# A change to a kernel

A Trainium2 kernel in raw Bass. Each change is traced through the code before it is run; then its result is given, and at the end why.

## The inputs

The reference program's inputs, by name, type and shape:

~~~text
x: float32 [12500, 128]
src: int32 [200000]
dst: int32 [200000]
edge_attr_4: float32 [200000, 4]
edge_weight: float32 [200000]
node_vec1: float32 [12500, 1]
L0_gnn_sc_ws: float32 [32, 32]
L0_gnn_sc_wv: float32 [32, 32]
L0_gnn_lin1_ws: float32 [32, 32]
L0_gnn_lin1_wv: float32 [32, 32]
L0_gnn_fc_w1: float32 [8, 64]
L0_gnn_fc_w2: float32 [64, 64]
L0_gnn_fc_w3: float32 [64, 128]
L0_gnn_lin2_ws: float32 [64, 32]
L0_gnn_lin2_wv: float32 [64, 32]
L0_gnn_alpha_w: float32 [64, 1]
~~~

## The kernel

This version passes the check below. Parts that the changes do not touch are left out, as marked.

~~~python
from contextlib import ExitStack
import numpy as np
import concourse.bass as bass
from concourse import mybir
F32 = mybir.dt.float32
I32 = mybir.dt.int32
ALU = mybir.AluOpType
ACT = mybir.ActivationFunctionType
AX_X = mybir.AxisListType.X
P = 128
NODES, DIM = 12500, 128
EDGES = 200000
MUL, RBF, HID = 32, 8, 64
CUTOFF = 6.0
EPS = 1e-5
TILES = 6
GROUP = TILES * P
SLOTS = 4
QUAD = SLOTS * GROUP
ITERS = EDGES // QUAD
assert EDGES - ITERS * QUAD <= GROUP
SEGS = 16
SEG = QUAD // SEGS
UNIT = 2 * SEG
UNITS = QUAD // (2 * UNIT)
EDGES_PAD = (ITERS + 2) * QUAD
GROUPS = (ITERS + 1) * SLOTS
OFFSET = [u * GROUP for u in range(SLOTS)]
PAIRS = TILES // 2
META = 5 * TILES
HALVES = 2
NEAR = P // HALVES
HALF_GROUP = GROUP // HALVES
assert HALF_GROUP == UNIT == PAIRS * P
NO_NODE = 1 << 20
NBLK = -(-NODES // P)
NB = 4
STEPS = NBLK // NB
REST = NBLK - STEPS * NB
REST_ROWS = [min(P, NODES - (STEPS * NB + j) * P) for j in range(REST)]
MSG = 8 * MUL
assert REST == 2 and NB == 4
ALPHA, COUNT, COLS = 0, DIM + 1, DIM + 2
LAST_ROWS = 112
assert PAIRS * LAST_ROWS >= EDGES - ITERS * QUAD and EDGES - ITERS * QUAD <= HALF_GROUP
SPAN = 4 * CUTOFF
TINY = 2e-5 / SPAN
FAR = 65536.0 / SPAN
ROUND = 1.5 * 2 ** 23
TURN = float(np.nextafter(np.float32(2 * np.pi), np.float32(0)))
def at_least(eng, sem, value):
    if not isinstance(value, int) or value > 0:
        eng.wait_ge(sem, value)
def gnn_kernel(nc, x, src, dst, sh, dist, node_vec, sc_ws, sc_wv, lin1_ws, lin1_wv,
               fc_w1, fc_w2, fc_w3, lin2_ws, lin2_wv, alpha_w, out):
    lin_table = nc.dram_tensor("lin_table", [NODES, DIM], F32, kind="Internal").ap()
    near_table = nc.dram_tensor("near_table", [GROUPS * P], F32, kind="Internal").ap()
    key_table = nc.dram_tensor("key_table", [GROUPS * GROUP], F32, kind="Internal").ap()
    def node_rows(table, step):
        return table[bass.ds(step * (NB * P), NB * P), :].rearrange("(b p) d -> p b d", p=P)
    def rest_rows(table, j):
        lo = (STEPS * NB + j) * P
        return table[lo:lo + REST_ROWS[j], :]
    def group_blocks():
        return [(b, min(P, GROUPS - b * P)) for b in range(-(-GROUPS // P))]
    GB = len(group_blocks())
    def padded(b):
        return (b * P + group_blocks()[b][1]) * GROUP > EDGES
    def window_steps(b):
        return sum(8 if padded(k) else 7 for k in range(b))
    def blocks(n):
        return NB if n < STEPS else REST
    def by_unit(ap):
        return ap.rearrange("p (h j) -> p h j", h=HALVES)
    def edges(i, u):
        return bass.ds(i * QUAD + OFFSET[u], GROUP)
    with ExitStack() as top:
        def sb(name, shape, dt=F32, ctx=top):
            return ctx.enter_context(nc.sbuf_tensor(name, shape, dt))
        agg = sb("agg", [P, (NBLK + 1) * COLS])
# ... lines 81 to 85 left out
        w3 = sb("w3", [P, 2, P])
        w_sc = sb("w_sc", [P, DIM])
        w_lin2 = sb("w_lin2", [P, 2, 1 + HID])
# ... lines 89 to 107 left out
        with ExitStack() as st:
            def s1(name, shape, dt=F32):
                return sb(name, shape, dt, st)
            def sem(name):
                return st.enter_context(nc.semaphore(name))
            XB, HB, OB = 6, 3, 3
# ... lines 114 to 146 left out
            psT = st.enter_context(nc.psum_tensor("psT", [P, 2, NB * P], F32))
            psN = st.enter_context(nc.psum_tensor("psN", [P, 2, NB, DIM], F32))
            psW = st.enter_context(nc.psum_tensor("psW", [P, 512], F32))
            psA = st.enter_context(nc.psum_tensor("psA", [P, 512], F32))
# ... lines 151 to 167 left out
            AGG = (NBLK + 1) * COLS
            CLEAR_POOL = AGG * 3 // 4
            PIECES = 16
            PAIRS_1 = -(-(STEPS + 1) // 2)
            def pair_cols(m):
                return slice(2 * m * NB, min(2 * (m + 1) * NB, NBLK))
            with nc.Block() as block:
                @block.sync
                def _(sp):
                    def load_x(n):
                        if n < STEPS:
                            sp.dma_start(xq[:, n % XB], node_rows(x, n)).then_inc(x_in[n % XB], 16)
                        else:
                            for r in range(REST):
                                sp.dma_start(xq[0:REST_ROWS[r], n % XB, r], rest_rows(x, r)).then_inc(x_in[n % XB], 16)
                    def store(n):
                        sp.wait_ge(evacuated, n + 1)
                        if n < STEPS:
                            sp.dma_start(node_rows(lin_table, n), lin_out[:, n % OB]).then_inc(lin_stored[n % OB], 16)
                        else:
                            for r in range(REST):
                                sp.dma_start(rest_rows(lin_table, r), lin_out[0:REST_ROWS[r], n % OB, r]).then_inc(lin_stored[n % OB], 16)
# ... lines 190 to 207 left out
                    def load_weights(n):
                        for tile, rows in parts[len(parts) * n // STEPS:len(parts) * (n + 1) // STEPS]:
                            sp.dma_start(tile, rows).then_inc(w_edges_in, 16)
# ... lines 211 to 244 left out
                    def normalize(n):
                        pool.wait_ge(mean_ready, n + 1)
                        at_least(pool, transposed, n - 1)
                        k = blocks(n)
                        mean = mean_all[:, n * NB:n * NB + k, 0].unsqueeze(2).to_broadcast([P, k, DIM])
                        pool.tensor_tensor(h[:, n % 2, 0:k, :], xq[:, n % XB, 0:k, :], mean, ALU.subtract).then_inc(h_ready, 1)
# ... lines 251 to 270 left out
                    def sqrt(m):
                        act.wait_ge(mean_ready, min(2 * m + 2, STEPS + 1))
                        cols = pair_cols(m)
                        act.activation(std[:, cols], mean_all[:, cols, 1], ACT.Sqrt, bias=eps[:, 0:1]).then_inc(std_ready, 1)
                    def copy_hT(n):
                        if n <= STEPS:
                            act.wait_ge(transposed, n + 1)
                            if n >= HB:
                                act.wait_ge(lin_done, n - HB + 1)
                            act.activation(hT[:, n % HB, 0:blocks(n) * P], psT[:, n % 2, 0:blocks(n) * P], ACT.Relu).then_inc(hT_ready, 1)
                    def evacuate(n):
                        act.wait_ge(lin_done, n + 1)
                        act.wait_ge(scale_set, n // 2 + 1)
                        at_least(act, lin_stored[n % OB], 16 * (n // OB))
                        for k in range(blocks(n)):
                            blk = n * NB + k
                            last = act.activation(lin_out[:, n % OB, k, :], psN[:, n % 2, k, :], ACT.Copy, scale=row_scale[:, blk:blk + 1])
                        last.then_inc(evacuated, 1)
# ... lines 289 to 302 left out
                    def turn(n):
                        if n <= STEPS:
                            pe.wait_ge(h_ready, n + 1)
                            at_least(pe, hT_ready, n - 1)
                            for k in range(blocks(n)):
                                last = pe.transpose(psT[:, n % 2, k * P:(k + 1) * P], h[:, n % 2, k, :], ident[:])
                            last.then_inc(transposed, 1)
                    def product(n):
                        pe.wait_ge(hT_ready, n + 1)
                        at_least(pe, evacuated, n - 1)
                        for k in range(blocks(n)):
                            last = pe.matmul(psN[:, n % 2, k, :], hT[:, n % HB, k * P:(k + 1) * P], w_lin1[:], start=True, stop=True)
                        last.then_inc(lin_done, 1)
                    def spread_windows():
                        pe.wait_ge(filled, 3)
                        pe.wait_ge(diag_ready, GB)
                        for b, n in group_blocks():
                            last = pe.matmul(psW[:, b * P:b * P + n], ones[0:n, :], base_diag[0:n, b, 0:n], start=True, stop=True)
                        last.then_inc(spread, 1)
                        pe.wait_ge(place_step, 1)
                        pe.wait_ge(attr_ready, 2)
                        for k in range(2):
                            last = pe.matmul(psA[0:1, k * P:(k + 1) * P], widest[:, k:k + 1], ident[:], start=True, stop=True)
                        last.then_inc(span_row, 1)
                    def spread_turns():
                        pe.wait_ge(place_step, 14)
                        pe.matmul(psA[:, 2 * P:2 * P + 1], ones[0:1, :], turns_needed[:, 0:1], start=True, stop=True).then_inc(turns_spread, 1)
# ... lines 330 to 341 left out
                def _(dve):
                    def stats(n):
                        dve.wait_ge(x_in[n % XB], 16 * (n // XB + (1 if n < STEPS else REST)))
                        at_least(dve, mean_ready, n - XB + 1)
                        for k in range(blocks(n)):
                            last = dve.bn_stats(bn[:, n % XB, k, :], xq[:, n % XB, k, :])
                        last.then_inc(bn_done, 1)
                    def means(n):
                        dve.wait_ge(bn_done, n + 1)
                        for k in range(blocks(n)):
                            last = dve.bn_aggr(mean_all[:, n * NB + k, :], bn[:, n % XB, k, :])
                        last.then_inc(mean_ready, 1)
                    def factor(m):
                        dve.wait_ge(std_ready, m + 1)
                        dve.reciprocal(rstd[:, pair_cols(m)], std[:, pair_cols(m)]).then_inc(rstd_ready, 1)
                    def scale(m):
                        dve.wait_ge(rstd_ready, m + 1)
                        dve.tensor_tensor(row_scale[:, pair_cols(m)], rstd[:, pair_cols(m)], attr_lin[:, pair_cols(m)], ALU.mult).then_inc(scale_set, 1)
                    def windows(b):
# ... lines 361 to 363 left out
                        def halves(rows):
                            return rows.rearrange("p (h e) -> p h e", h=HALVES)
                        dve.tensor_reduce(near0[0:n, b, :], halves(dst_f[0:n, b, :]), AX_X, ALU.min).then_inc(win_step, 1)
                        values = dst_f[0:n, b, :]
                        if padded(b):
# ... lines 369 to 373 left out
                        dve.wait_ge(win_step, window_steps(b) + 1)
                        dve.tensor_scalar(near0[0:n, b, :], near0[0:n, b, :], float(NODES - 1), None, ALU.min).then_inc(win_step, 1)
                        dve.wait_ge(win_step, win + 3)
                        dve.tensor_tensor(near_span[0:n, b * HALVES:(b + 1) * HALVES], most[0:n, b, :], near0[0:n, b, :], ALU.subtract).then_inc(win_step, 1)
                        dve.tensor_tensor(least[0:n, b:b + 1], near0[0:n, b, 0:1], near0[0:n, b, 1:2], ALU.min).then_inc(win_step, 1)
                        dve.tensor_tensor(span[0:n, b:b + 1], most[0:n, b, 0:1], most[0:n, b, 1:2], ALU.max).then_inc(win_step, 1)
                        dve.wait_ge(win_step, win + 6)
                        dve.tensor_tensor(span[0:n, b:b + 1], span[0:n, b:b + 1], least[0:n, b:b + 1], ALU.subtract).then_inc(win_step, 1)
                        dve.tensor_scalar(base_diag[0:n, b, :], ident[0:n, :], least[0:n, b:b + 1], None, ALU.mult).then_inc(diag_ready, 1)
                    def widest_span():
                        dve.wait_ge(win_step, window_steps(GB))
                        dve.tensor_reduce(widest[:, 0:1], near_span[:], AX_X, ALU.max).then_inc(near_step, 1)
                        dve.wait_ge(near_step, 1)
                        dve.tensor_reduce(widest[:, 1:2], span[:], AX_X, ALU.max).then_inc(place_step, 1)
                        dve.memset(win_at[:], float(-P)).then_inc(place_step, 1)
# ... lines 389 to 411 left out
                    def near_turns():
                        dve.wait_ge(turns_spread, 1)
                        dve.tensor_scalar(near_end[:], psA[:, 2 * P:2 * P + 1], float(NEAR), None, ALU.mult).then_inc(place_step, 1)
                        dve.tensor_scalar(near_at[:], psA[:, 2 * P:2 * P + 1], -1.0, float(NEAR), ALU.add, ALU.mult).then_inc(place_step, 1)
                    for w in (w_lin1, w_sc_m, w1, w2, w_lin2, w3):
                        dve.memset(w[:], 0.0).then_inc(weights_zeroed, 1)
                    dve.memset(agg[:, CLEAR_POOL:], 0.0).then_inc(agg_zero, 1)
                    stats(0)
                    dve.wait_ge(iotas, 2)
# ... lines 421 to 458 left out
                    dve.tensor_scalar(w1[:], w1[:], per_harmonic[:, 0:1], float(-CUTOFF / (SPAN * np.pi)), ALU.mult, ALU.mult).then_inc(const_step, 1)
                    dve.tensor_scalar(w3[:], w3[:], float(HID ** -0.5), None, ALU.mult).then_inc(const_step, 1)
        passes = nc.values_load(passes_i[0:1, 0:1], min_val=1, max_val=-(-NODES // NEAR) * NBLK)
        with ExitStack() as st:
            def s2(name, shape, dt=F32):
                return sb(name, shape, dt, st)
            sems = []
            def sem(name):
                sems.append(st.enter_context(nc.semaphore(name)))
                return sems[-1]
# ... lines 469 to 488 left out
            frac = s2("frac", [P, 2, SEG])
            rbf = s2("rbf", [P, SEG])
            h1 = s2("h1", [P, 2, UNIT])
            h2 = s2("h2", [P, SLOTS, UNIT])
            onehot = s2("onehot", [P, 2, TILES, NEAR])
            lin_sh = s2("lin_sh", [P, TILES, 3, MUL])
            dot = s2("dot", [P, TILES, MUL])
            lin_sh0 = s2("lin_sh0", [P, 2, TILES, DIM])
            w_s = s2("w_s", [P, TILES, MUL])
            msg = s2("msg", [P, 2, TILES, MSG + 1])
            ps_skip = st.enter_context(nc.psum_tensor("ps_skip", [P, NB * P], F32))
            ps_h2 = st.enter_context(nc.psum_tensor("ps_h2", [P, 512], F32))
            ps_w = st.enter_context(nc.psum_tensor("ps_w", [P, 8 * P], F32))
            ps_mix = st.enter_context(nc.psum_tensor("ps_mix", [P, 2, 512], F32))
            ps_near, ps_sumT, ps_h1 = ps_mix[:, 0, 0:MSG + 1], ps_mix[:, 1, 0:MSG], ps_mix[:, :, 512 - SEG:]
            assert MSG + 1 + SEG <= 512
            ps_meta = st.enter_context(nc.psum_tensor("ps_meta", [P, 512], F32))
            ps_k, ps_quot = ps_meta[:, SLOTS * META:SLOTS * META + SEG], ps_meta[:, 512 - SEG:]
            assert SLOTS * META + 2 * SEG <= 512
            ps_l2 = ps_w[:, TILES * P:TILES * P + COLS]
            key_step = sem("key_step")
            key_out = [sem(f"key_out{b}") for b in range(GB)]
            src_in = [sem(f"src_in{u}") for u in range(SLOTS)]
            key_in = [sem(f"key_in{u}") for u in range(SLOTS)]
            harm_in = [sem(f"harm_in{u}") for u in range(SLOTS)]
            gathered = [sem(f"gathered{u}") for u in range(SLOTS)]
            dist_landed, far_step, blk_ready = sem("dist_landed"), sem("far_step"), sem("blk_ready")
            far_set = sem("far_set")
            square_ready, cut_ready, half_ready = sem("square_ready"), sem("cut_ready"), sem("half_ready")
            k_ready, frac_ready, sine_ready, rbf_ready = sem("k_ready"), sem("frac_ready"), sem("sine_ready"), sem("rbf_ready")
            h1_done, h1_ready, h2_done, h2_ready = sem("h1_done"), sem("h1_ready"), sem("h2_done"), sem("h2_ready")
            w_ready, w_read, msg_ready, sums_ready = sem("w_ready"), sem("w_read"), sem("msg_ready"), sem("sums_ready")
            onehot_ready, lin_sh_ready, dot_ready = sem("onehot_ready"), sem("lin_sh_ready"), sem("dot_ready")
            lin_sh0_ready, w_s_ready, o00_ready, o10_ready = (
                sem("lin_sh0_ready"), sem("w_s_ready"), sem("o00_ready"), sem("o10_ready"))
            lo_added, agg_ready, meta_ready = sem("lo_added"), sem("agg_ready"), sem("meta_ready")
            near_ready, near_copied, sumT_ready, l2_ready = sem("near_ready"), sem("near_copied"), sem("sumT_ready"), sem("l2_ready")
            near_in = [sem(f"near_in{u}") for u in range(SLOTS)]
            recip_done, quot_ready = sem("recip_done"), sem("quot_ready")
            state_step, near_step, near_out, far_ready, harm_ready = sem("state_step"), sem("near_step"), sem("near_out"), sem("far_ready"), sem("harm_ready")
            x_landed, centered, rows_turned, hT_ready, sc_done, sc_scaled, skip_ready = (
                sem("x_landed"), sem("centered"), sem("rows_turned"), sem("hT_ready"), sem("sc_done"), sem("sc_scaled"), sem("skip_ready"))
            def w_part(i):
                return ps_w[:, 0:TILES * P].rearrange("p (t w c) -> p t w c", t=TILES, c=MUL)[:, :, i, :]
            def held(i):
                return slice(0, TILES, HALVES) if isinstance(i, int) and i == ITERS else slice(0, TILES)
            def landed(i):
                return 16 * (TILES * ITERS + PAIRS) if isinstance(i, int) and i == ITERS else 16 * TILES * (i + 1)
            def ps_slot(u):
                return ps_meta[:, u * META:(u + 1) * META]
            def ps_key(u):
                return ps_slot(u)[:, 4 * TILES:]
            def harm_col(t):
                return 4 * (t % HALVES * PAIRS + t // HALVES)
            def sh_vec(u):
                harm = ps_slot(u)[:, 0:4 * TILES].rearrange("p (t m) -> p t m", m=4)
                return harm[:, :, 1:4].unsqueeze(3).to_broadcast([P, TILES, 3, MUL])
            def lin_s(u):
                return lin_g[:, u, :, 0:MUL]
            def lin_v(u):
                return lin_g[:, u, :, MUL:].rearrange("p t (m c) -> p t m c", m=3)
            REST_X = 16 * REST
            def skip_rows(i):
                return [(b, REST_ROWS[b]) for b in range(REST)] if isinstance(i, int) else [(b, P) for b in range(NB)]
            def skip_block(i, b):
                return STEPS * NB + b if isinstance(i, int) else i * NB + (b - NB)
            KEY_STEPS = HALVES
            NEAR_FIRST, NEAR_PER = GB + 3, 2
            NEAR_STEPS = [NEAR_FIRST + NEAR_PER * (b + 1) for b in range(GB)]
            def message(u):
                m = msg[:, u % 2]
                vec = m[:, :, 2 * MUL:MSG].rearrange("p t (m o c) -> p t m o c", m=3, o=2)
                return m[:, :, 0:MUL], m[:, :, MUL:2 * MUL], vec[:, :, :, 0, :], vec[:, :, :, 1, :]
            def spread_m(ap):
                return ap.unsqueeze(2).to_broadcast([P, TILES, 3, MUL])
            with nc.Fori(0, passes):
                with nc.Block() as block:
                    @block.sync
                    def _(sp):
                        def load_src(i, u):
                            sp.dma_start(by_unit(src_ix[:, u, :]), src[edges(i, u)].rearrange("(h p j) -> p h j", h=HALVES, j=PAIRS)).then_inc(src_in[u], 16)
                        def load_harm(i, u):
                            sp.dma_start(by_unit(meta[:, u, 0:4 * TILES]), sh[edges(i, u), :].rearrange("(h p j) m -> p h (j m)", h=HALVES, j=PAIRS)).then_inc(harm_in[u], 16)
                        def load_key(i, u):
                            sp.dma_start(meta[:, u, 4 * TILES:], key_table[edges(i, u)].rearrange("(p t) -> p t", t=TILES)).then_inc(key_in[u], 16)
                        def load_dist(i):
                            parts = dist[bass.ds(i * QUAD, QUAD)].rearrange("(s p c) -> p s c", p=2, c=SEG)
                            for part in range(2):
                                sp.dma_start(dist_in[part * HID:(part + 1) * HID], parts[part].unsqueeze(1).to_broadcast([SEGS // 2, RBF, SEG])).then_inc(
                                    dist_landed, 8 * 2)
                        def load_near(i, u):
                            sp.dma_start(near_at_node[:, u:u + 1], near_table[bass.ds((i * SLOTS + u) * P, P)].rearrange("(p o) -> p o", o=1)).then_inc(near_in[u], 16)
                        def load_rest():
                            for b, rows in skip_rows(0):
                                sp.dma_start(x_in[0:rows, b], rest_rows(x, b)).then_inc(x_landed, 16)
                        def load_step(n):
                            sp.dma_start(x_in[:], node_rows(x, n)).then_inc(x_landed, 16)
# ... lines 586 to 589 left out
                        def store_keys(b):
                            n = group_blocks()[b][1]
                            sp.wait_ge(near_step, NEAR_STEPS[b])
                            sp.dma_start(near_table[b * P * P:(b * P + n) * P].rearrange("(g e) -> g e", e=P), near_key[0:n, b, :]).then_inc(near_out, 16)
                            sp.wait_ge(key_step, KEY_STEPS * (b + 1))
                            sp.dma_start(key_table[b * P * GROUP:(b * P + n) * GROUP].rearrange("(g e) -> g e", e=GROUP),
                                         key_all[0:n, b % 2, :]).then_inc(key_out[b], 16)
# ... lines 597 to 609 left out
                        def body(i, share):
                            for u in range(SLOTS):
                                sp.wait_ge(gathered[u], 16 * TILES * (i + 1))
                                load_src(i + 1, u)
                                if u == 0:
                                    sp.wait_ge(quot_ready, i + 2)
                                    load_dist(i + 2)
                                sp.wait_ge(msg_ready, i * SLOTS + u + 1)
                                load_key(i + 1, u)
                                load_near(i + 1, u)
# ... lines 620 to 640 left out
                    def _(pool):
                        def gather(i, u, first=False):
                            if not first:
                                pool.wait_ge(src_in[u], 16 * i)
                                pool.wait_ge(w_s_ready, i * SLOTS + u - SLOTS + 1)
                                pool.nop(nofuse=True)
                            rows = slice(0, LAST_ROWS if isinstance(i, int) and i == ITERS else P)
                            for t in range(TILES)[held(i)]:
                                col = t % HALVES * PAIRS + t // HALVES
                                pool.indirect_dma_start(
                                    lin_g[rows, u, t, :], None, lin_table,
                                    bass.IndirectOffsetOnAxis(ap=src_ix[rows, u, col:col + 1], axis=0)).then_inc(gathered[u], 16)
                        for u in range(SLOTS):
                            gather(0, u, first=True)
# ... lines 655 to 658 left out
                        for u in range(SLOTS):
                            pool.wait_ge(gathered[u], landed(ITERS if u == 0 else ITERS - 1))
                        pool.dma_reset()
                    @block.tensor
                    def _(pe):
                        def layer1(i, k):
                            i, k = i + k // UNITS, k % UNITS
                            if k == 0:
                                pe.wait_ge(rbf_ready, i + 1)
                            at_least(pe, h1_ready, i * UNITS + k)
                            pe.nop(nofuse=True)
                            for part in range(2):
                                lo = part * HID + k // 2 * 4 * RBF
                                rows = slice(lo, lo + 4 * RBF)
                                mm = pe.matmul(ps_h1[:, part, :], w1[rows, k % 2, :], rbf[rows, :], start=True, stop=True)
                            mm.then_inc(h1_done, 1)
                        def layer2(i, k):
                            i, k = i + k // UNITS, k % UNITS
                            pe.wait_ge(h1_ready, i * UNITS + k + 1)
                            at_least(pe, h2_ready, i * UNITS + k)
                            pe.nop(nofuse=True)
                            for lo in (0, HID):
                                mm = pe.matmul(ps_h2[lo:lo + HID, 0:UNIT], w2[lo:lo + HID, lo:lo + HID], h1[lo:lo + HID, k % 2, :], start=True, stop=True)
                            mm.then_inc(h2_done, 1)
                        def layer3(i, u):
                            i, u = i + u // SLOTS, u % SLOTS
                            pe.wait_ge(h2_ready, i * UNITS + u + 1)
                            at_least(pe, w_read, i * SLOTS + u)
                            at_least(pe, agg_ready, i * SLOTS + u - 1)
                            cols = h2[:, u, :].rearrange("p (c j) -> p j c", j=PAIRS)
                            for j in range(PAIRS):
                                mm = pe.matmul(ps_w[:, 2 * j * P:(2 * j + 2) * P], cols[:, j, :], w3[:], start=True, stop=True)
                            mm.then_inc(w_ready, 1)
                        def near_layer(i, u, beside_h1=False):
                            n = i * SLOTS + u
                            if beside_h1:
                                pe.wait_ge(h1_ready, n + 4)
                            pe.wait_ge(msg_ready, n + 1)
                            at_least(pe, near_copied, n)
                            pe.nop(nofuse=True)
                            for j in range(PAIRS):
                                for half in range(1 if isinstance(i, int) and i == ITERS else HALVES):
                                    t = j * HALVES + half
                                    mm = pe.matmul(ps_near[half * NEAR:(half + 1) * NEAR], onehot[:, u % 2, t, :], msg[:, u % 2, t, :],
                                                   start=(j == 0), stop=(j == PAIRS - 1))
                            mm.then_inc(near_ready, 1)
                        def segment_sum(i, u):
                            n = i * SLOTS + u
                            pe.wait_ge(near_copied, n + 1)
                            pe.wait_ge(far_ready, n + 1)
                            at_least(pe, sumT_ready, n)
                            for c in range(2):
                                mm = pe.matmul(ps_sumT[:, c * P:(c + 1) * P], near_sums[:, u % 2, c * P:(c + 1) * P], far_hot[:, u, :], start=True, stop=True)
                            mm.then_inc(sums_ready, 1)
                        def node_layer(i, u):
                            n = i * SLOTS + u
                            pe.wait_ge(sumT_ready, n + 1)
                            pe.wait_ge(w_read, min(n + 2, ITERS * SLOTS + 1) if isinstance(n, int) else n + 2)
                            pe.wait_ge(agg_ready, n + 1)
                            pe.matmul(ps_l2[:, COUNT:COLS], far_hot[:, u, :], near_sums[:, u % 2, MSG:], start=True, stop=True)
                            pe.matmul(ps_l2[:, 0:1 + HID], sumT[:, u % 2, 0:P], w_lin2[:, 0, :], start=True, stop=True)
                            pe.matmul(ps_l2[:, 1 + HID:COUNT], sumT[:, u % 2, P:], w_lin2[:, 1, 0:HID], start=True, stop=True).then_inc(l2_ready, 1)
                        def turn_rows(i):
                            pe.wait_ge(centered, i + 1)
                            at_least(pe, sc_scaled, i)
                            for b, rows in skip_rows(i):
                                mm = pe.transpose(ps_skip[:, b * P:b * P + rows], rows_in[0:rows, b, :], ident[0:rows, 0:rows])
                            mm.then_inc(rows_turned, 1)
                        def skip_layer(i):
                            pe.wait_ge(hT_ready, i + 1)
                            for b, rows in skip_rows(i):
                                mm = pe.matmul(ps_skip[0:rows, b * P:(b + 1) * P], hT_in[:, b * P:b * P + rows], w_sc[:], start=True, stop=True)
                            mm.then_inc(sc_done, 1)
                        layer1(0, 0)
                        layer1(0, 1)
                        layer2(0, 0)
                        layer1(0, 2)
                        layer2(0, 1)
                        layer3(0, 0)
                        def body(i, share=False, last=False):
                            for u in range(SLOTS):
                                if share and u == 1:
                                    turn_rows(i)
                                if u > 0:
                                    node_layer(i, u - 1)
                                elif not isinstance(i, int) or i > 0:
                                    node_layer(i - 1, SLOTS - 1)
                                more = not last or u + 3 <= SLOTS
                                if more:
                                    layer1(i, u + 3)
                                layer3(i, u + 1)
                                near_layer(i, u, more)
                                if not last or u + 2 <= SLOTS:
                                    layer2(i, u + 2)
                                segment_sum(i, u)
                                if share and u == 1:
                                    skip_layer(i)
                        body(0, share=True)
                        with pe.Fori(1, STEPS + 1) as i:
                            body(i, share=True)
                        with pe.Fori(STEPS + 1, ITERS - 1) as i:
                            body(i)
                        body(ITERS - 1, last=True)
# ... lines 762 to 766 left out
                    def _(act):
                        def distances(i):
                            act.wait_ge(dist_landed, 32 * (i + 1))
                            at_least(act, quot_ready, i)
                            act.activation(far[:], dist_in[:], ACT.Abs, scale=float(1 / SPAN)).then_inc(far_step, 1)
                        def sines(i):
                            act.wait_ge(frac_ready, i + 1)
                            act.activation(frac[:], frac[:], ACT.Sin, scale=TURN).then_inc(sine_ready, 1)
                            act.wait_ge(sine_ready, i + 1)
                            act.activation(frac[:, 1, :], frac[:, 1, :], ACT.Square).then_inc(square_ready, 1)
                        def silu1(i, k):
                            i, k = i + k // UNITS, k % UNITS
                            act.wait_ge(h1_done, i * UNITS + k + 1)
                            at_least(act, h2_done, i * UNITS + k - 1)
                            act.activation(h1[:, k % 2, :].rearrange("p (a c) -> p a c", c=SEG), ps_h1, ACT.Silu,
                                           scale=float(RBF ** -0.5)).then_inc(h1_ready, 1)
                        def silu2(i, k):
                            i, k = i + k // UNITS, k % UNITS
                            act.wait_ge(h2_done, i * UNITS + k + 1)
                            at_least(act, w_ready, i * SLOTS - SLOTS + k + 1)
                            act.activation(h2[:, k, :], ps_h2[:, 0:UNIT], ACT.Silu,
                                           scale=float(HID ** -0.5)).then_inc(h2_ready, 1)
                        def scale_lin(i, u):
                            i, u = i + u // SLOTS, u % SLOTS
                            n = i * SLOTS + u
                            act.wait_ge(gathered[u], landed(i))
                            act.wait_ge(harm_in[u], 16 * (i + 1))
                            at_least(act, w_s_ready, n - 1)
                            for j in range(TILES)[held(i)]:
                                last = act.activation(lin_sh0[:, u % 2, j, :], lin_g[:, u, j, :], ACT.Copy, scale=meta[:, u, harm_col(j):harm_col(j) + 1])
                            last.then_inc(lin_sh0_ready, 1)
                        def copy_near(i, u):
                            n = i * SLOTS + u
                            act.wait_ge(near_ready, n + 1)
                            at_least(act, l2_ready, n - 1)
                            act.activation(near_sums[:, u % 2, :], ps_near, ACT.Copy).then_inc(near_copied, 1)
                        def copy_sums(i, u):
                            act.wait_ge(sums_ready, i * SLOTS + u + 1)
                            act.activation(sumT[:, u % 2, :], ps_sumT, ACT.Copy).then_inc(sumT_ready, 1)
                        def center(i):
                            act.wait_ge(x_landed, REST_X + 16 * i)
                            for b, rows in skip_rows(i):
                                last = act.activation(rows_in[0:rows, b, :], x_in[0:rows, b, :], ACT.Relu, bias=minus_mean[0:rows, bass.ds(skip_block(i, b), 1)])
                            last.then_inc(centered, 1)
                        def copy_rows(i):
                            act.wait_ge(rows_turned, i + 1)
                            blk, rows = skip_rows(i)[-1]
                            act.activation(hT_in[:, 0:blk * P + rows], ps_skip[:, 0:blk * P + rows], ACT.Copy).then_inc(hT_ready, 1)
                        def scale_sc(i):
                            act.wait_ge(sc_done, i + 1)
                            for b, rows in skip_rows(i):
                                last = act.activation(rows_in[0:rows, b, :], ps_skip[0:rows, b * P:(b + 1) * P], ACT.Copy,
                                                      scale=row_scale[0:rows, bass.ds(skip_block(i, b), 1)])
                            last.then_inc(sc_scaled, 1)
# ... lines 821 to 859 left out
                    def _(dve):
                        def advance():
# ... lines 862 to 870 left out
                            dve.tensor_scalar(win_lo[:], least[:], win_at[:, 0:1], None, ALU.add).then_inc(state_step, 1)
                            dve.tensor_scalar(blk_i[:], blk_f[:], float(NBLK - 1), None, ALU.min).then_inc(blk_ready, 1)
                            dve.wait_ge(state_step, 7)
                            dve.tensor_scalar(win_hi[:], win_lo[:], float(P), None, ALU.add).then_inc(state_step, 1)
                            dve.tensor_scalar(near_lo[:], near0[:], near_at[:, 0:1], -1.0, ALU.add, ALU.add).then_inc(state_step, 1)
                            dve.wait_ge(state_step, 9)
                            for b in range(GB):
                                dve.tensor_tensor(near_node[:, b, :].rearrange("p (h r) -> p h r", h=HALVES),
                                                  iota1[:, 0:NEAR].unsqueeze(1).to_broadcast([P, HALVES, NEAR]),
                                                  near_lo[:, b, :].unsqueeze(2).to_broadcast([P, HALVES, NEAR]), ALU.add).then_inc(near_step, 1)
                            dve.wait_ge(near_step, GB)
                            dve.tensor_copy(near_node_i[:], near_node).then_inc(near_step, 1)
# ... lines 883 to 902 left out
                        def quotient(i):
                            at_least(dve, rbf_ready, i)
                            dve.wait_ge(far_step, 2 * i + 2)
                            dve.reciprocal(ps_quot, far[:]).then_inc(recip_done, 1)
                            dve.wait_ge(recip_done, i + 1)
                            dve.scalar_tensor_tensor(out=ps_quot, in0=dist_in[:], scalar=CUTOFF, in1=ps_quot,
                                                     op0=ALU.is_le, op1=ALU.mult).then_inc(quot_ready, 1)
                        dve.memset(msg[:, :, :, MSG:], 1.0).then_inc(agg_ready, 1)
                        advance()
                        keys(0)
                        def fractions(i):
                            dve.wait_ge(far_step, 2 * i + 1)
                            dve.tensor_scalar(far[:], far[:], TINY, FAR, ALU.max, ALU.min).then_inc(far_step, 1)
                            dve.wait_ge(far_step, 2 * i + 2)
                            dve.tensor_scalar(ps_k, far[:], per_turn[:, 0:1], ROUND, ALU.mult, ALU.add).then_inc(k_ready, 1)
                            dve.tensor_scalar(turn_half[:], far[:], ROUND / 2, -ROUND / 2, ALU.add, ALU.add).then_inc(half_ready, 1)
                            dve.wait_ge(k_ready, 2 * i + 1)
                            dve.tensor_scalar(ps_k, ps_k, -ROUND, None, ALU.add).then_inc(k_ready, 1)
                            dve.wait_ge(half_ready, i + 1)
                            at_least(dve, square_ready, i)
                            dve.tensor_tensor(frac[:, 1, :], far[:], turn_half[:], ALU.subtract)
                            dve.wait_ge(k_ready, 2 * i + 2)
                            dve.scalar_tensor_tensor(out=frac[:, 0, :], in0=far[:], scalar=per_turn[:, 0:1], in1=ps_k,
                                                     op0=ALU.mult, op1=ALU.subtract).then_inc(frac_ready, 1)
                        def basis(i):
                            dve.wait_ge(square_ready, i + 1)
                            dve.wait_ge(quot_ready, i + 1)
                            dve.scalar_tensor_tensor(out=ps_quot, in0=frac[:, 1, :], scalar=-1.0, in1=ps_quot,
                                                     op0=ALU.add, op1=ALU.mult).then_inc(cut_ready, 1)
                            at_least(dve, h1_done, i * UNITS)
                            dve.wait_ge(cut_ready, i + 1)
                            dve.tensor_tensor(rbf[:], frac[:, 0, :], ps_quot, ALU.mult).then_inc(rbf_ready, 1)
                        def products(i, u):
                            dve.wait_ge(harm_in[u], 16 * (i + 1))
                            dve.wait_ge(key_in[u], 16 * (i + 1))
                            dve.wait_ge(near_in[u], 16 * (i + 1))
                            dve.tensor_copy(ps_slot(u)[:, 0:4 * TILES].rearrange("p (j h m) -> p j h m", j=PAIRS, h=HALVES),
                                            meta[:, u, 0:4 * TILES].rearrange("p (h j m) -> p j h m", h=HALVES, j=PAIRS)).then_inc(harm_ready, 1)
                            dve.tensor_copy(ps_key(u), meta[:, u, 4 * TILES:]).then_inc(meta_ready, 1)
                            dve.wait_ge(gathered[u], landed(i))
                            h = held(i)
                            dve.wait_ge(harm_ready, i * SLOTS + u + 1)
                            dve.tensor_tensor(lin_sh[:, h], lin_v(u)[:, h], sh_vec(u)[:, h], ALU.mult).then_inc(lin_sh_ready, 1)
                        def columns(i, u):
                            n = i * SLOTS + u
# ... lines 948 to 956 left out
                            dve.tensor_tensor(onehot[:, u % 2, h], iota1[:, 0:NEAR].unsqueeze(1).to_broadcast([P, TILES, NEAR])[:, h],
                                              ps_key(u).unsqueeze(2).to_broadcast([P, TILES, NEAR])[:, h], ALU.is_equal).then_inc(onehot_ready, 1)
                            dve.wait_ge(lin_sh_ready, n + 1)
                            dve.tensor_reduce(dot[:, h], lin_sh[:, h].rearrange("p t m c -> p t c m"), AX_X, ALU.add).then_inc(dot_ready, 1)
                        def late(i, u, sooner=None):
                            n = i * SLOTS + u
                            o00, o11, o01, o10 = message(u)
                            h = held(i)
                            scaled = lin_sh0[:, u % 2]
                            dve.wait_ge(w_ready, n + 1)
                            dve.wait_ge(lin_sh0_ready, n + 1)
                            dve.tensor_tensor(o10[:, h], scaled[:, h, MUL:].rearrange("p t (m c) -> p t m c", m=3), spread_m(w_part(2))[:, h],
                                              ALU.mult).then_inc(o10_ready, 1)
                            dve.tensor_tensor(o00[:, h], scaled[:, h, 0:MUL], w_part(0)[:, h], ALU.mult).then_inc(o00_ready, 1)
                            dve.tensor_tensor(w_s[:, h], w_part(1)[:, h], lin_s(u)[:, h], ALU.mult).then_inc(w_s_ready, 1)
                            dve.wait_ge(dot_ready, n + 1)
                            dve.scalar_tensor_tensor(out=o11[:, h], in0=dot[:, h], scalar=float(3 ** -0.5), in1=w_part(3)[:, h],
                                                     op0=ALU.mult, op1=ALU.mult).then_inc(w_read, 1)
                            if sooner:
                                accumulate(*sooner)
                            dve.wait_ge(w_s_ready, n + 1)
                            dve.tensor_tensor(o01[:, h], spread_m(w_s[:])[:, h], sh_vec(u)[:, h], ALU.mult).then_inc(msg_ready, 1)
                        def skip_sum(i):
                            dve.wait_ge(sc_scaled, i + 1)
                            if isinstance(i, int):
                                for b, rows in skip_rows(i):
                                    lo = skip_block(i, b) * DIM
                                    last = dve.tensor_tensor(skip[0:rows, lo:lo + DIM], rows_in[0:rows, b, :], x_in[0:rows, b, :], ALU.add)
                            else:
                                last = dve.tensor_tensor(skip[:, bass.ds(skip_block(i, 0) * DIM, NB * DIM)], rows_in[:].rearrange("p b d -> p (b d)"),
                                                         x_in[:].rearrange("p b d -> p (b d)"), ALU.add)
                            last.then_inc(skip_ready, 1)
                        def accumulate(i, u):
                            n = i * SLOTS + u
                            g = i * SLOTS + OFFSET[u] // GROUP
                            blk = dve.value_load(blk_i[0:1, bass.ds(g, 1)], min_val=0, max_val=NBLK - 1)
                            dve.wait_ge(l2_ready, n + 1)
                            dve.wait_ge(agg_ready, n + 1)
                            for k, (part, added) in enumerate(((at_lo, lo_added), (at_hi, agg_ready))):
                                rows = agg[:, bass.ds(blk * COLS + k * COLS, COLS)]
                                dve.scalar_tensor_tensor(out=rows, in0=ps_l2, scalar=part[:, bass.ds(g, 1)],
                                                         in1=rows, op0=ALU.mult, op1=ALU.add).then_inc(added, 1)
                        fractions(0)
                        quotient(0)
                        basis(0)
                        for b in range(1, GB):
                            keys(b)
                        dve.wait_ge(blk_ready, 1)
                        products(0, 0)
                        columns(0, 0)
                        late(0, 0)
                        fractions(1)
# ... lines 1009 to 1040 left out
        with ExitStack() as st:
            def s3(name, shape, dt=F32):
                return sb(name, shape, dt, st)
            def sem(name):
                return st.enter_context(nc.semaphore(name))
            BY_ACT = 3
# ... lines 1047 to 1058 left out
            def by_parts(t):
                if len(t.shape) == 2:
                    return t[:, 0:MUL], t[:, MUL:].rearrange("p (m c) -> p m c", m=3)
                return t[:, :, 0:MUL], t[:, :, MUL:].rearrange("p b (m c) -> p b m c", m=3)
            def in_parts(t):
                if len(t.shape) == 2:
                    return t[:, 0:MUL], t[:, MUL:].rearrange("p (c m) -> p m c", m=3)
                return t[:, :, 0:MUL], t[:, :, MUL:].rearrange("p b (c m) -> p b m c", m=3)
            with nc.Block() as block:
                @block.sync
                def _(sp):
                    for n in range(STEPS):
                        sp.wait_ge(new_ready, n + 1)
                        sp.dma_start(node_rows(out, n), result[:, n * NB:(n + 1) * NB, :]).then_inc(out_stored, 16)
                    sp.wait_ge(new_ready, STEPS + 1)
                    for r in range(REST):
                        sp.dma_start(rest_rows(out, r), result[0:REST_ROWS[r], STEPS * NB + r, :]).then_inc(out_stored, 16)
                    sp.wait_ge(out_stored, 16 * (STEPS + REST))
                @block.vector
                def _(dve):
                    dve.tensor_scalar(count[:], whole[:, :, COUNT], 1.0, None, ALU.max).then_inc(at_least_one, 1)
                    dve.wait_ge(at_least_one, 1)
                    dve.reciprocal(inv[:], count[:]).then_inc(inv_ready, 1)
# ... lines 1082 to 1102 left out
                def _(act):
                    act.wait_ge(pre_ready, 1)
                    act.activation(alpha[:], pre[:], ACT.Tanh).then_inc(alpha_ready, 1)
                    act.wait_ge(gain_ready, 1)
                    for n in range(STEPS):
                        at_least(act, new_ready, n - 1)
                        for j in range(BY_ACT):
                            blk = n * NB + j
                            last = act.activation(grown[:, n % 2, j, :], whole[:, blk, 1:COUNT], ACT.Copy, scale=gain[:, blk:blk + 1])
                        last.then_inc(grown_ready, 1)
def kernel(x, src, dst, edge_attr_4, edge_weight, node_vec1, L0_gnn_sc_ws, L0_gnn_sc_wv, L0_gnn_lin1_ws, L0_gnn_lin1_wv,
# ... lines 1114 to 1116 left out
    def padded(a, n, fill):
        a = np.ascontiguousarray(a)
        return np.concatenate([a, np.full((n - a.shape[0],) + a.shape[1:], fill, a.dtype)])
# ... lines 1120 to 1128 left out
    for name, a in inputs.items():
        arrays[f"in_{name}"] = np.ascontiguousarray(a)
        args.append(nc.dram_tensor(f"in_{name}", arrays[f"in_{name}"].shape, mybir.dt.from_np(arrays[f"in_{name}"].dtype),
                                   kind="ExternalInput").ap())
    args.append(nc.dram_tensor("out_dram", (NODES, DIM), F32, kind="ExternalOutput").ap())
# ... lines 1134 to 1136 left out
~~~

## The check

Each version is built for the chip and then run in the instruction-level simulator with its race detector on. The run must end, and the outputs must be finite and agree with the reference within bounds. A version can fail by a data race, a semaphore race, a deadlock, NaN or inf, wrong values, a read of memory that it has not written, or a refusal by the build. The simulator fills memory that was never written with NaN and refuses most reads of bytes that still belong to an earlier tile. The race detector takes semaphore waits and drains, with what follows from them, as order. Queue order serves between TensorE's matmuls and transposes, except in the row-tile case below; on another engine it does not order a compute instruction's write after an earlier compute instruction's read, whatever the distance. It also counts as data races, when nothing orders them, two engines on one PSUM bank and 32-partition quadrant, reads included; two matmuls from different row tiles of one tiling mode into one bank and quadrant; and two Pool instructions in which different Q7 cores both read or both write the same 16 partitions, the cores being counted from each operand's start partition. A wait on an engine's compute instruction covers its earlier compute instructions. Most reads of SBUF or PSUM bytes last written under another tensor's name are refused, padding included.

## Change 1, to the kernel above

~~~diff
--- before.py
+++ after.py
@@ -498,14 +498,15 @@
             msg = s2("msg", [P, 2, TILES, MSG + 1])
             ps_skip = st.enter_context(nc.psum_tensor("ps_skip", [P, NB * P], F32))
             ps_h2 = st.enter_context(nc.psum_tensor("ps_h2", [P, 512], F32))
-            ps_w = st.enter_context(nc.psum_tensor("ps_w", [P, 8 * P], F32))
+            ps_w = st.enter_context(nc.psum_tensor("ps_w", [P, TILES, 2 * P], F32))
             ps_mix = st.enter_context(nc.psum_tensor("ps_mix", [P, 2, 512], F32))
             ps_near, ps_sumT, ps_h1 = ps_mix[:, 0, 0:MSG + 1], ps_mix[:, 1, 0:MSG], ps_mix[:, :, 512 - SEG:]
             assert MSG + 1 + SEG <= 512
             ps_meta = st.enter_context(nc.psum_tensor("ps_meta", [P, 512], F32))
             ps_k, ps_quot = ps_meta[:, SLOTS * META:SLOTS * META + SEG], ps_meta[:, 512 - SEG:]
             assert SLOTS * META + 2 * SEG <= 512
-            ps_l2 = ps_w[:, TILES * P:TILES * P + COLS]
+            ps_l2 = ps_w[:, 0:2, P:P + COLS // 2]
+            assert COLS == 2 * (1 + HID) and COUNT == COLS - 1
             key_step = sem("key_step")
             key_out = [sem(f"key_out{b}") for b in range(GB)]
             src_in = [sem(f"src_in{u}") for u in range(SLOTS)]
@@ -529,7 +530,7 @@
             x_landed, centered, rows_turned, hT_ready, sc_done, sc_scaled, skip_ready = (
                 sem("x_landed"), sem("centered"), sem("rows_turned"), sem("hT_ready"), sem("sc_done"), sem("sc_scaled"), sem("skip_ready"))
             def w_part(i):
-                return ps_w[:, 0:TILES * P].rearrange("p (t w c) -> p t w c", t=TILES, c=MUL)[:, :, i, :]
+                return ps_w[:, :, i * MUL:(i + 1) * MUL]
             def held(i):
                 return slice(0, TILES, HALVES) if isinstance(i, int) and i == ITERS else slice(0, TILES)
             def landed(i):
@@ -686,8 +687,10 @@
                             at_least(pe, w_read, i * SLOTS + u)
                             at_least(pe, agg_ready, i * SLOTS + u - 1)
                             cols = h2[:, u, :].rearrange("p (c j) -> p j c", j=PAIRS)
-                            for j in range(PAIRS):
-                                mm = pe.matmul(ps_w[:, 2 * j * P:(2 * j + 2) * P], cols[:, j, :], w3[:], start=True, stop=True)
+                            for n in range(TILES):
+                                j, half = n % PAIRS, n % HALVES
+                                rows = slice(half * HID, (half + 1) * HID)
+                                mm = pe.matmul(ps_w[:, HALVES * j + half, 0:P], cols[rows, j, :], w3[rows, half, :], start=True, stop=True)
                             mm.then_inc(w_ready, 1)
                         def near_layer(i, u, beside_h1=False):
                             n = i * SLOTS + u
@@ -715,9 +718,9 @@
                             pe.wait_ge(sumT_ready, n + 1)
                             pe.wait_ge(w_read, min(n + 2, ITERS * SLOTS + 1) if isinstance(n, int) else n + 2)
                             pe.wait_ge(agg_ready, n + 1)
-                            pe.matmul(ps_l2[:, COUNT:COLS], far_hot[:, u, :], near_sums[:, u % 2, MSG:], start=True, stop=True)
-                            pe.matmul(ps_l2[:, 0:1 + HID], sumT[:, u % 2, 0:P], w_lin2[:, 0, :], start=True, stop=True)
-                            pe.matmul(ps_l2[:, 1 + HID:COUNT], sumT[:, u % 2, P:], w_lin2[:, 1, 0:HID], start=True, stop=True).then_inc(l2_ready, 1)
+                            pe.matmul(ps_l2[:, 1, HID:], far_hot[:, u, :], near_sums[:, u % 2, MSG:], start=True, stop=True)
+                            pe.matmul(ps_l2[:, 0, :], sumT[:, u % 2, 0:P], w_lin2[:, 0, :], start=True, stop=True)
+                            pe.matmul(ps_l2[:, 1, 0:HID], sumT[:, u % 2, P:], w_lin2[:, 1, 0:HID], start=True, stop=True).then_inc(l2_ready, 1)
                         def turn_rows(i):
                             pe.wait_ge(centered, i + 1)
                             at_least(pe, sc_scaled, i)
@@ -993,7 +996,7 @@
                             dve.wait_ge(l2_ready, n + 1)
                             dve.wait_ge(agg_ready, n + 1)
                             for k, (part, added) in enumerate(((at_lo, lo_added), (at_hi, agg_ready))):
-                                rows = agg[:, bass.ds(blk * COLS + k * COLS, COLS)]
+                                rows = agg[:, bass.ds(blk * COLS + k * COLS, COLS)].rearrange("p (a c) -> p a c", a=2)
                                 dve.scalar_tensor_tensor(out=rows, in0=ps_l2, scalar=part[:, bass.ds(g, 1)],
                                                          in1=rows, op0=ALU.mult, op1=ALU.add).then_inc(added, 1)
                         fractions(0)
~~~

### Trace

1. Hunks in order.
 - `ps_w` grows from `[P, 8 * P]` to `[P, TILES, 2 * P]`.
 - `ps_l2` becomes `ps_w[:, 0:2, P:P + COLS // 2]`, with a new assert.
 - `w_part(i)` slices the new shape directly.
 - `layer3` issues six half-height matmuls instead of three full-height ones, using `h2`, `w3`, `ps_w` and the same `w_ready`.
 - `node_layer` addresses `ps_l2` in three dimensions.
 - `accumulate` views its `agg` rows as `[P, 2, 65]`.

2. PSUM space. The new `ps_w` holds 6 * 256 = 1536 fp32, or 6144 bytes, which is three banks instead of two. The printed phase-two tensors then take ps_skip 1, ps_h2 1, ps_w 3, ps_mix 2 and ps_meta 1, which is 8 banks. The Trainium skill's PSUM page gives 8 banks of 2 KiB per partition, so the printed set fits exactly. Lines 469 to 488 are left out, so a further PSUM tensor there cannot be excluded, but none is named in printed code.

3. Bank map of `ps_w`. Tile t starts at fp32 column 256t. Tiles 0 and 1 lie in the tensor's bank 0, tiles 2 and 3 in bank 1, and tiles 4 and 5 in bank 2. Each matmul output is 128 columns at the start of a 256-column slot, so none crosses a bank.

4. `ps_l2` shape. COLS = 130 and HID = 64, so the assert reads 130 == 2 * 65 and 129 == 129. It covers columns 128 to 192 of slots 0 and 1, all in bank 0. The weights for tiles 0 and 1 occupy columns 0 to 127 of the same slots, so there is no byte overlap. The three `node_layer` writes cover `[0, 0:65]`, `[1, 0:64]` and `[1, 64:65]`. Flat columns 0 to 64, 65 to 128 and 129 match the old `0:1 + HID`, `1 + HID:COUNT` and `COUNT:COLS`. Every element is written before `l2_ready`.

5. `accumulate`. The `agg` slice has 130 contiguous columns, and `"p (a c) -> p a c"` with a=2 gives `[P, 2, 65]`, equal in shape and order to `ps_l2`. There is one PSUM tensor input, with `rows` in SBUF, so the operands are legal for VectorE. This closes on the matching element order.

6. Does sharing bank 0 between `ps_l2` and weights set PE against DVE? Before the change, `ps_l2` began at column 768, in bank 1 together with tiles 4 and 5, so the same instruction pairs met in one bank. For `node_layer(n)`, `pe.wait_ge(w_read, ... n + 2)` waits for the last `w_part` read of `late(n + 1)`, and `agg_ready >= n + 1` waits for the accumulate of n - 1. For `layer3(n)`, `w_read >= n` covers the weight reads of `late(n - 1)`, and `agg_ready >= n - 1` covers the accumulate of n - 3. The accumulate of n - 2 comes as `sooner` in a `late` call or elsewhere in DVE's `body`, which is left out. If it sits in `late(n)`, `dve.wait_ge(w_ready, n + 1)` puts it after `layer3(n)`. Its exact place is not settled by printed lines, so nothing is charged here.

7. `start=True` in bank 0. By the PSUM page it clears written bits, not data, over the bank. Neither `layer3` nor `node_layer` accumulates over several matmuls: every one has `start=True, stop=True`. Clearing the bits of a neighbour therefore harms no sum.

8. `layer3` coverage, by hand:
 - n=0: j=0, half=0, rows 0 to 63, slot 0, bank 0.
 - n=1: j=1, half=1, rows 64 to 127, slot 3, bank 1.
 - n=2: j=2, half=0, rows 0 to 63, slot 4, bank 2.
 - n=3: j=0, half=1, rows 64 to 127, slot 1, bank 0.
 - n=4: j=1, half=0, rows 0 to 63, slot 2, bank 1.
 - n=5: j=2, half=1, rows 64 to 127, slot 5, bank 2.
 All six slots are written once. `cols[rows, j, :]` is `[64, 128]` and `w3[rows, half, :]` is `[64, 128]`, starting at the same partition, 0 or 64. The values equal the old product provided `w3` is zero in the other half's rows. `w3` is zeroed in printed code, but its loading is left out (weights), so this stays conditional.

9. Is there an order between the matmuls of one call? Rows 0 to 63 and rows 64 to 127 form two row tiles of one mode: K=64, with all 128 output partitions. n=0 and n=3 write bank 0 in all four quadrants from different row tiles. n=1 and n=4 do so in bank 1, and n=2 and n=5 in bank 2. The loop contains no `wait_ge`; the only increment is `mm.then_inc(w_ready, 1)` after n=5. No full-height matmul stands between them.

10. Does the interleaving over `n % PAIRS` close that? It puts neighbours in different banks and pairs of one bank three instructions apart. n=0 and n=2 share a row tile, as do n=1 and n=3, so queue order chains 0, 2, 4 and 1, 3, 5. No such chain links 0 to 3. The tensor engine page says matmuls start and complete in program order, yet it shows those from different row groups overlapping a few nanoseconds apart. The PSUM page says that row tiles may not access one bank at the same time, with synchronisation left to software, and that a meeting raises an error or gives silently wrong sums. The three-apart spacing makes an actual meeting less likely, but spacing is not a wait. The check accepts queue order on TensorE except across row tiles of one tiling mode in one bank and quadrant, which is exactly this pair.

11. Comparison with nearby row tiling. `layer1` writes its two parts into different banks of `ps_mix`, and its next call waits on `h1_ready`. `layer2` uses rows 0 and 64 but writes partitions 0 to 63 and 64 to 127, so the quadrants differ. `layer3` has neither separation.

12. Between calls, n=0 of the next `layer3` follows `at_least(pe, w_read, ...)`, which comes from a DVE instruction that waited on `w_ready`. A wait on n=5 covers the earlier matmuls, so separate calls are ordered. `node_layer` is full height, hence another tiling mode, and queue order serves there.

13. Weighing. Space, shapes and values close on the printed lines, and the bank sharing with `accumulate` depends on unseen placement. The open fault is step 9: `pe.matmul(ps_w[:, HALVES * j + half, 0:P], ...)` at n=0 and n=3 in the first `layer3(0, 0)`, same bank and quadrants, different row tiles, no wait. It is present on every schedule and met before any output exists. The forecast is a data race, with some doubt left for a detector that credits the chain through same-tile matmuls.

Verdict before the run: it fails with a data race (chance of passing: 17 in 100).

### Result

The version failed with a data race.

~~~text
PsumBankConflict: PSUM bank conflict (core 0): PE WRITE(ps_w) and the earlier PE WRITE(ps_w) both use PSUM bank 2, partitions 0-31, and nothing orders them: the earlier instruction is PE instruction #214 and engine PE is only synchronized with PE instructions through #209. PSUM collision: two Tensor Engine matmuls from different row tiles (stationary operands at SBUF partitions 0 and 64, tiling mode 64x128) write the same PSUM bank quadrant (partitions 0-127 and 0-127) without ordering. The PE array runs different row tiles of one tiling mode concurrently; on trn2 this is NRT error 1004 (PSUM_COLLISION) at 4 or more fp32 columns per matmul and silently wrong sums at 1-2 columns.
Prior Instruction I-1884 :  PE Matmult wait:S[h2_ready]>=1 out=[dt.float32@ps_w_set:[[1536, 128], [1, 128]]] in=[dt.float32@w3_set:[[256, 64], [1, 128]], dt.float32@h2_set:[[1536, 64], [3, 128]]] start_tensor_calc=True stop_tensor_calc=True tile_size=(64, 128) tile_position=(0, 0) 
Current Instruction I-1887 :  PE Matmult out=[dt.float32@ps_w_set+256:[[1536, 128], [1, 128]]] in=[dt.float32@w3_set+16512:[[256, 64], [1, 128]], dt.float32@h2_set+98304:[[1536, 64], [3, 128]]] start_tensor_calc=True stop_tensor_calc=True tile_size=(64, 128) tile_position=(64, 0) 
~~~

## Trying a fix

Step 9 found this fault. Instructions I-1884 and I-1887 are n=0 and n=3 of `layer3(0, 0)`, at ps_w+0 and ps_w+256, both in bank 2, from row tiles 0 and 64. A repair needs a completion wait between the batches n=0..2 and n=3..5, which also orders the other two bank pairs.

~~~diff
--- before.py
+++ after.py
@@ -520,4 +520,5 @@
             h1_done, h1_ready, h2_done, h2_ready = sem("h1_done"), sem("h1_ready"), sem("h2_done"), sem("h2_ready")
             w_ready, w_read, msg_ready, sums_ready = sem("w_ready"), sem("w_read"), sem("msg_ready"), sem("sums_ready")
+            w_half = sem("w_half")
             onehot_ready, lin_sh_ready, dot_ready = sem("onehot_ready"), sem("lin_sh_ready"), sem("dot_ready")
             lin_sh0_ready, w_s_ready, o00_ready, o10_ready = (
@@ -689,4 +690,8 @@
                             cols = h2[:, u, :].rearrange("p (c j) -> p j c", j=PAIRS)
                             for n in range(TILES):
+                                if n == PAIRS:
+                                    mm.then_inc(w_half, 1)
+                                    pe.wait_ge(w_half, i * SLOTS + u + 1)
+                                    pe.nop(nofuse=True)
                                 j, half = n % PAIRS, n % HALVES
                                 rows = slice(half * HID, (half + 1) * HID)
~~~

The increment on n=2 covers n=0 and n=1, so the wait orders every same-bank pair; within each batch the banks differ. The count rises once per call, as `w_ready` does. The new semaphore joins `sems`, which the left-out lines likely clear on each pass. Risks are that clearing, the unseen tail, and a hidden conflict between `ps_l2` and the weights, whose instruction pairs already shared a bank before the change. These weigh less than the closed fault. Chance of passing: 85 in 100.

The patched version passed the check.

The pass confirms that the wait on `w_half` orders each same-bank pair, and that the new count and the shared `ps_l2` bank hold in the simulator; the patched version was not run on a chip. It cures the fault and keeps the six half-height matmuls, but gives up overlap between the batches: n=3 now also waits for n=2, in another bank. The clearing of `sems` was a guess at left-out lines, and the pass tests it only if the run makes more than one pass of `nc.Fori(0, passes)`, a number that is not printed. The try's "needs" is too strict: one wait between the batches is one repair, and outputs moved so that each same-bank pair comes from one row tile would be another.

## Why change 1 failed

The PSUM page of the Trainium skill leaves it to software to keep different row tiles out of one bank at the same time, and the check takes no queue order between different row tiles of one tiling mode in one bank and quadrant. Before the change each `layer3` matmul read `cols[:, j, :]` over all 128 rows, so there was a single row tile and queue order served.

A chip would be exposed too: that page reports error 1004 at 4 or more columns, and here there are 128. Whether instructions three apart really meet is not run.

The trace in hindsight. Steps 8 to 10 decided it and hold. The banks recount to 1 + 1 + 3 + 2 + 1 = 8, and the build reached simulation, which settles the space doubt of step 2. Step 13's doubt about a detector crediting the same-tile chain is settled: it does not. Steps 6 and 8 rest on the left-out DVE `body` and the left-out loading of `w3`. The failing run stopped too early to test either; the patched version keeps both the `ps_l2` placement and the `w3` row split, and its pass bears them out under this check. Step 10's "less likely" is a guess, not run. The trace named no second definite fault, and none showed.

To carry over. When a full-height matmul is split into partial-row matmuls, list each one's stationary start partition, bank and output quadrants; two from different row tiles of one mode that share a bank and quadrant need a completion wait or an explicit drain between them, or outputs moved to separate banks or quadrants, and spacing them with other matmuls is not a wait.
